# A change to a kernel

A Trainium2 kernel in Tile. Each change is traced through the code before it is run; then its result is given, and at the end why.

## The inputs

From the reference program:

~~~python
kernel_name = 'mk_metaformer_d2_conv_nchw256_5c52e0'
~~~

The reference program's inputs, by name, type and shape:

~~~text
x: float32 [4, 256, 32, 32]
L0_conv_qkv_w: float32 [512, 256]
L0_conv_qkv_b: float32 [512]
L0_conv_proj_w: float32 [256, 256]
L0_conv_proj_b: float32 [256]
L0_conv_pe_w: float32 [256, 1, 3, 3]
L0_conv_pe_b: float32 [256]
L0_conv_g1_w: float32 [128, 256]
L0_conv_g1_b: float32 [128]
L0_conv_g2_w: float32 [1, 128]
L0_conv_g2_b: float32 [1]
L0_ffn_router_w: float32 [8, 256]
L0_ffn_w1: float32 [8, 256, 256]
L0_ffn_b1: float32 [8, 256]
L0_ffn_w2: float32 [8, 256, 256]
L0_ffn_b2: float32 [8, 256]
L1_conv_A_log: float32 [256, 16]
L1_conv_D: float32 [256]
L1_conv_W_delta: float32 [256, 256]
L1_conv_b_delta: float32 [256]
L1_conv_W_B: float32 [256, 16]
L1_conv_W_C: float32 [256, 16]
L1_ffn_Wr: float32 [256, 8]
L1_ffn_br: float32 [8]
L1_ffn_ln_g: float32 [8, 256]
L1_ffn_ln_b: float32 [8, 256]
L1_ffn_W1: float32 [8, 256, 1024]
L1_ffn_b1: float32 [8, 1024]
L1_ffn_W2: float32 [8, 1024, 256]
L1_ffn_b2: float32 [8, 256]
~~~

## The kernel

This version passes the check below. Parts that the changes do not touch are left out, as marked.

~~~python
import math
from contextlib import ExitStack
from itertools import chain
import concourse.bass as bass
import concourse.tile as tile
from concourse import mybir
from concourse.bass import ts
from concourse.masks import make_identity
from concourse._compat import with_exitstack
F32 = mybir.dt.float32
F16 = mybir.dt.float16
BF16 = mybir.dt.bfloat16
# ... lines 13 to 17 left out
PSUM = bass.MemoryType.PSUM
P = 128
B = 4
C = 256
CT = C // P
HW = 32
L = HW * HW
# ... lines 25 to 34 left out
NS = 16
SCALE = KD ** -0.5
T = 256
# ... lines 38 to 41 left out
NUMBERS = 1152
W = C + 2
W0 = C + 3
FIRST, SECOND = (2 * (i + 1) * L // T + E - 1 for i in range(2))
# ... lines 46 to 48 left out
QS = 2.0 ** -10
# ... lines 50 to 57 left out
def metaformer(ctx: ExitStack, tc: tile.TileContext, t: dict, out: bass.AP):
    nc = tc.nc
    cons = ctx.enter_context(tc.tile_pool(name="cons", bufs=1))
    ident = cons.tile([P, P], F32, tag="ident", name="ident")
# ... lines 62 to 72 left out
    def load(pool, name, shape, src=None, eng=None):
        w = pool.tile(shape, F32, tag=name, name=name)
        (eng or nc.scalar).dma_start(w, t[name] if src is None else src)
        return w
    def load_rows(pool, name, cols):
        return load(pool, name, [P, CT, cols], t[name].rearrange("(c p) o -> p c o", p=P))
    def layer_norm_steps(dst, src, eps, room, psum, tag):
        sq = room("ln_sq")
        for h in range(NHALF):
            cols = ts(h, HALF)
# ... lines 83 to 94 left out
        ve, sd, r0, rr, rs = (room(f"ln_{i}") for i in ("ve", "sd", "r0", "rr", "rs"))
# ... lines 96 to 111 left out
    def layer_norm(dst, src, eps, pool, psum, tag):
        for _ in layer_norm_steps(dst, src, eps, lambda n: pool.tile([P, CT, L] if n == "ln_sq" else [P, NT], F32,
                                                                     tag=n, name=n), psum, tag):
            pass
    dram = ctx.enter_context(tc.tile_pool(name="slots", bufs=1, space=bass.MemoryType.DRAM))
# ... lines 117 to 127 left out
    with ExitStack() as st:
        wp = st.enter_context(tc.tile_pool(name="a_w", bufs=1))
# ... lines 130 to 136 left out
        pe_w = load(wp, "pe_w", [P, CT, 9])
        pe_b = load(wp, "pe_b", [P, CT])
        g1b = load(wp, "g1b", [P, 1])
        g2 = load(wp, "g2", [P, 1])
        g2b = load(wp, "g2b", [P, 1])
        nc.vector.tensor_scalar(bqk[:, 0:2], bqk[:, 0:2], QS, None, ALU.mult)
        drop = wp.tile([P, P], BF16, tag="drop", name="drop")
        nc.vector.tensor_scalar(drop, ident, -BIG * QS, None, ALU.mult)
# ... lines 145 to 163 left out
        p2 = st.enter_context(tc.tile_pool(name="a_p2", bufs=2))
# ... lines 165 to 180 left out
        class Group:
            def __init__(self, b, g):
                self.b, self.g = b, g
            def steps(self, pause=False):
# ... lines 185 to 188 left out
                for dst, i in ((self.q, g), (self.k, 2 + g)):
                    for h in range(NHALF):
# ... lines 191 to 195 left out
                        if dst is self.q:
                            nc.scalar.activation(dst[:, ts(h, HALF)], qp, AF.Identity, bias=bqk[:, i : i + 1],
                                                 scale=QS)
# ... lines 199 to 203 left out
                for h in range(NHALF):
                    tp = bank("ktp")
                    for i in range(4):
                        nc.tensor.transpose(tp[:, ts(i, P)], self.k[:, ts(h * 4 + i, P)], ident)
                    yield True
                    nc.scalar.copy(kT[:, ts(h, 4), :].rearrange("p a b -> p (a b)"), tp)
# ... lines 210 to 235 left out
                sd = p2.tile([P, NT, 4], F32, tag="sd", name="sd", bufs=1)
                nc.vector.tensor_tensor(sd, mo[:, 0], mo[:, 0], ALU.mult)
                nc.vector.tensor_tensor(sd, mo[:, 1], sd, ALU.subtract)
                nc.vector.tensor_scalar(sd, sd, 0.0, None, ALU.max)
                root = p2.tile([P, NT, 4], F32, tag="root", name="root", bufs=1)
                nc.vector.tensor_scalar(root.bitcast(I32), sd.bitcast(I32), 0.5, ROOT_BITS, ALU.mult, ALU.add)
                inv = p2.tile([P, NT, 4], F32, tag="inv", name="inv", bufs=1)
                nc.vector.reciprocal(inv, root)
                nc.vector.tensor_tensor(inv, inv, sd, ALU.mult)
                nc.vector.tensor_tensor(sd, root, inv, ALU.add)
                self.small = p2.tile([P, NT, 4], F32, tag="small", name="small")
                nc.vector.tensor_scalar(self.small, mo[:, 1], 100.0 * QS * QS, None, ALU.is_le)
                if pause:
# ... lines 249 to 252 left out
                nc.vector.scalar_tensor_tensor(t0, sd, half_z, mo[:, 0], ALU.mult, ALU.add)
                nc.vector.tensor_scalar(sd, sd, rate, None, ALU.mult)
                nc.vector.tensor_tensor(self.around[:, :, 0, 0, :], t0, sd, ALU.subtract)
                nc.vector.tensor_tensor(self.around[:, :, 1, 0, :], t0, sd, ALU.add)
                for e in range(2):
                    nc.vector.tensor_copy(self.around[:, :, e, 1, :], ends[:, e])
        class Image:
            def __init__(self, b):
                self.b, self.vT = b, [None, None]
            def values(self, g):
                b = self.b
                self.vT[g] = wk.tile([P, NT, P], F32, tag=f"vT{g}", name="vT")
                for r in range(NT // 4):
# ... lines 266 to 273 left out
                    nc.scalar.copy(self.vT[g][:, ts(r, 4), :].rearrange("p n c -> p (n c)"), vp)
                    yield False
            def taps(self, c):
# ... lines 277 to 279 left out
                for k in range(9):
                    nc.gpsimd.tensor_scalar(diag[:, k, :], ident, pe_w[:, c, k : k + 1], None, ALU.mult)
                yield None
                return diag
            def rest(self):
                b = self.b
                vpad = wk.tile([P, CT, HW + 2, HW + 2], F32, tag="vpad", name="vpad")
                nc.gpsimd.memset(vpad, 0.0)
                diag = yield from self.taps(0)
                for c in range(CT):
                    for h in range(NHALF):
# ... lines 291 to 295 left out
                        nc.scalar.activation(vpad[:, c, 1 + 16 * h : 17 + 16 * h, 1 : HW + 1],
                                             vp.rearrange("p (r w) -> p r w", w=HW), AF.Identity,
                                             bias=bv_col[:, c : c + 1])
                        yield False
                for c in range(CT):
                    if c:
                        diag = yield from self.taps(c)
                    for h in range(NHALF):
                        ap_ = bank("ap_")
                        for k in range(9):
                            ky, kx = divmod(k, 3)
                            nc.tensor.matmul(ap_, diag[:, k, :],
                                             vpad[:, c, 16 * h + ky : 16 * h + ky + 16, kx : kx + HW],
# ... lines 309 to 335 left out
        class Half:
            def __init__(self, i, b, g, a, n):
                self.i, self.b, self.g, self.a, self.n = i, b, g, a, n
                self.lane, self.m = i % 2, a * 2 + n
                self.sp, self.s = [], []
            def row(self, r):
                return self.s[r // 2][:, r % 2]
            def count_act(self, r, thr, u):
                junk = p2.tile([P, L], I8, tag="junk_a", name="junk_a", bufs=1)
                nc.scalar.activation(junk, self.row(r), AF.Sign, bias=thr, scale=-1.0, accum_out=u)
# ... lines 346 to 357 left out
            def scores(self, h):
                sp = [wide_ps("sp").rearrange("p (j k) -> p j k", j=2) for _ in range(2)]
# ... lines 360 to 363 left out
            def take(self, e):
                self.s.append(wk.tile([P, 2, L], F32, tag="s", name="s_n", bufs=8))
                for h in range(NHALF):
                    nc.scalar.copy(self.s[e][:, :, ts(h, HALF)], self.sp[h][e])
# ... lines 368 to 399 left out
            def mask(self, after):
                self.drops = []
                for r in range(4):
                    dr = wk.tile([P, L], BF16, tag=f"dr{self.n}{r}", name="dr", bufs=2 - self.n)
                    ins = nc.gpsimd.tensor_scalar(dr, self.row(r), self.last[:, r : r + 1], None, ALU.is_lt)
                    if r == 0 and after is not None:
# ... lines 406 to 437 left out
        class Pair:
            def __init__(self, halves, image):
                self.halves, self.image = halves, image
                self.b, self.g, self.a, self.group = halves[0].b, halves[0].g, halves[0].a, halves[0].group
            def weights(self, mp):
                group = self.group
                self.sT = [wide_ps("sT").rearrange("p (j m q) -> p j m q", j=2, m=2) for _ in range(2)]
# ... lines 445 to 454 left out
            def exps(self):
                self.ex = []
                for e in range(2):
                    self.ex.append(p2.tile([P, 2, 2, 2 * P], F32, tag="ex", name="ex", bufs=3))
                    nc.scalar.activation(self.ex[e], self.sT[e], AF.Exp, scale=SCALE / QS)
# ... lines 460 to 485 left out
        def plan(first, needed, steps, places=range(PLACES)):
            todo.append([first, needed, steps, False, places])
        for b in range(B):
            i = b * PER
            plan((i + 4) * PLACES + 3, i + 8, groups[b, 1].steps())
            plan((i + 8) * PLACES, i + 13, images[b].values(1))
            if b + 1 < B:
                plan((i + 12) * PLACES + 3, i + 16, groups[b + 1, 0].steps())
# ... lines 494 to 497 left out
        def beside(i, place=None):
            place_now[0] = place or 0
            while True:
                ready = [w for w in todo if w[0] <= i * PLACES + (place or 0) and (place is None or place in w[4])]
                w = next((w for w in todo if w[3]), None) or min(ready, key=lambda w: w[1], default=None)
                if w is None:
# ... lines 504 to 506 left out
                except StopIteration:
                    todo.remove(w)
                    if place is None:
                        return
                    w[3] = False
                if w[3] is not False:
                    return
        def due(i):
            while any(w[1] <= i for w in todo):
                beside(i)
# ... lines 517 to 521 left out
        def turn(i):
# ... lines 523 to 530 left out
            beside(i, 0)
# ... lines 532 to 548 left out
            beside(i, 1)
# ... lines 550 to 558 left out
            beside(i, 2)
# ... lines 560 to 573 left out
            beside(i, 3)
# ... lines 575 to 582 left out
            beside(i, 4)
# ... lines 584 to 594 left out
        def normed(b):
            x_in = wide("x_in")
            nc.sync.dma_start(x_in, image(b))
            yield from layer_norm_steps(x[b], x_in, 1e-6, lambda n: wide(n) if n == "ln_sq" else
# ... lines 599 to 612 left out
        def thresholds():
# ... lines 614 to 653 left out
            nc.scalar.activation(rate, zz, AF.Exp, scale=0.5)
# ... lines 655 to 662 left out
        with tc.manual_schedule():
            norms = [normed(b) for b in range(B)]
            gates = [gated(b) for b in range(B)]
            lead = [groups[0, 0].steps(pause=True), images[0].values(0)]
            def beside_norms():
                while lead[0] is not None:
                    went = next(lead[0], "end")
                    if went is None:
                        lead.append(lead.pop(0))
                        if lead[0] is None:
                            return
                    if went == "end":
                        lead[0] = None
                    if went is True:
# ... lines 677 to 683 left out
            for gate in gates:
                for _ in range(3):
                    next(gate, None)
                    beside_norms()
            while lead[0] is not None:
                beside_norms()
            aim, aim_lo, aim_hi, z, half_z, rate, ends = thresholds()
            for _ in lead[1]:
# ... lines 692 to 705 left out
    def attention_by_bits(st):
        wp = st.enter_context(tc.tile_pool(name="a_w", bufs=1))
# ... lines 708 to 713 left out
        bqk = load(wp, "bqk", [P, 4])
        bv_row = load(wp, "bv_row", [1, C])
        bv_col = load(wp, "bv_col", [P, CT])
        bproj = load(wp, "bproj", [P, CT])
        pe_w = load(wp, "pe_w", [P, CT, 9])
        pe_b = load(wp, "pe_b", [P, CT])
        g1b = load(wp, "g1b", [P, 1])
        g2 = load(wp, "g2", [P, 1])
        g2b = load(wp, "g2b", [P, 1])
        diag = wp.tile([P, CT, 9, P], F32, tag="diag", name="diag")
        for c in range(CT):
            for k in range(9):
                nc.gpsimd.tensor_scalar(diag[:, c, k, :], ident, pe_w[:, c, k : k + 1], None, ALU.mult)
# ... lines 727 to 733 left out
        p2 = st.enter_context(tc.tile_pool(name="a_p2", bufs=2))
        with tc.For_i(0, B, 1) as b:
            nc.sync.dma_start(xb, t["x"][bass.ds(b, 1)].rearrange("o (c p) n -> p (o c) n", p=P))
            layer_norm(xn, xb, 1e-6, wk, ps1, "m")
            vpad = wk.tile([P, CT, HW + 2, HW + 2], F32, tag="vpad", name="vpad")
            nc.gpsimd.memset(vpad, 0.0)
            for c in range(CT):
                for h in range(NHALF):
# ... lines 742 to 745 left out
                    nc.scalar.activation(
                        vpad[:, c, 1 + 16 * h : 17 + 16 * h, 1 : HW + 1],
                        vp.rearrange("p (r w) -> p r w", w=HW), AF.Identity, bias=bv_col[:, c : c + 1])
            vT = wk.tile([P, NT, C], F32, tag="vT", name="vT")
            for n in range(NT):
# ... lines 751 to 754 left out
                nc.scalar.copy(vT[:, n, :], vp)
            oT = wk.tile([P, NT, C], F32, tag="oT", name="oT")
            for g in range(2):
# ... lines 758 to 766 left out
                for j in range(4):
# ... lines 768 to 770 left out
                    for n in range(NT):
# ... lines 772 to 776 left out
                        nc.scalar.copy(s_n, sp)
# ... lines 778 to 805 left out
                    for n in range(NT):
# ... lines 807 to 810 left out
                        nc.scalar.activation(pr, s[n], AF.Exp, bias=top[:, one], scale=SCALE)
# ... lines 812 to 822 left out
                        for h in range(NHALF):
                            tp = ps1.tile([P, 4, P], F32, tag="tp", name="tp")
                            for i in range(4):
                                nc.tensor.transpose(tp[:, i, :], pr[:, ts(h * 4 + i, P)], ident)
                            nc.scalar.copy(pT[:, ts(h, 4), :], tp)
# ... lines 828 to 835 left out
            for c in range(CT):
                for h in range(NHALF):
                    ap_ = ps1.tile([P, HALF], F32, tag="m", name="ap_")
                    for k in range(9):
                        ky, kx = divmod(k, 3)
                        nc.tensor.matmul(ap_, diag[:, c, k, :],
                                         vpad[:, c, 16 * h + ky : 16 * h + ky + 16, kx : kx + HW],
                                         start=(k == 0), stop=False)
                    for i in range(4):
                        nc.tensor.matmul(ap_[:, ts(i, P)], oT[:, h * 4 + i, ts(c, P)], ident,
# ... lines 846 to 859 left out
    with tc.tile_pool(name="g_ps", bufs=1, space=PSUM) as pool_p, tc.tile_pool(name="g_sb", bufs=1) as pool_s:
# ... lines 861 to 871 left out
    rw1 = load(cons, "rw1", [P, CT, E], t["wr1"].rearrange("(c p) o -> p c o", p=P))
    brs = load(cons, "brs", [P, E], t["br1"][0].partition_broadcast(P))
    rw0 = load(cons, "rw0", [P, CT, E], t["rw0"].rearrange("(c p) o -> p c o", p=P))
# ... lines 875 to 877 left out
    slot = kept("slot", [2, NT], I32)
# ... lines 879 to 886 left out
    before = kept("before", [P])
# ... lines 888 to 905 left out
    class Tiles:
        def __init__(self, name, size):
            self.size = size
            self.expert = kept(f"{name}_expert", [size])
            self.which = rt.tile([1, 2, size], I32, tag=f"{name}_which", name=f"{name}_which")
        def fill(self, room, tiles, begun):
            ends, leap = room([E]), room([E])
            past, use, block = room([self.size, E]), room([self.size, E]), room([self.size])
# ... lines 914 to 929 left out
        def fill_in_phases(self, room, upto, psum, tag):
            V = PHASES * E
            both, ends, base, leap, past = (room([V]) for _ in range(5))
            pair, over = room([2]), room([1])
# ... lines 934 to 952 left out
            for _ in range(PHASES - 1):
# ... lines 954 to 957 left out
            for k in range(2):
                nc.tensor.matmul(rows[:, k], pair[:, k : k + 1].to_broadcast([P, P]), ident, start=True, stop=True)
# ... lines 960 to 963 left out
    def route(b, layer, tok, slot, space, psum, tag, keep_hots=None, keep_rank=None):
        used = 0
        def room(shape):
            nonlocal used
            size = math.prod(shape)
# ... lines 969 to 973 left out
        eq, hot1, hot2 = room([NT, E]), *(keep_hots or (room([NT, E]), room([NT, E])))
        red, m1, m2 = room([NT]), room([NT]), room([NT])
# ... lines 976 to 981 left out
        if layer == 0:
            nc.vector.tensor_reduce(m1, lg1, AX.X, ALU.max)
            nc.vector.tensor_tensor(lg1, lg1, m1.unsqueeze(2).to_broadcast(wide), ALU.subtract)
            nc.scalar.activation(lg1, lg1, AF.Exp)
# ... lines 986 to 1006 left out
        else:
            nc.vector.tensor_tensor(m2, m2, m1, ALU.subtract)
            nc.scalar.activation(m2, m2, AF.Exp)
        both, tote, keep, cum = room([NT, E]), room([E, NT]), room([E, NT]), room([E, NT])
# ... lines 1011 to 1019 left out
        place, pick, slotf = room([E, NT]), room([NT, E]), room([NT])
# ... lines 1021 to 1029 left out
        nc.vector.tensor_tensor_scan(cum.rearrange("p e n -> p (e n)"), keep.rearrange("p e n -> p (e n)"),
                                     tote.rearrange("p e n -> p (e n)"), 0.0, ALU.mult, ALU.add)
        nc.vector.tensor_tensor(place, place, cum, ALU.add)
        nc.vector.tensor_tensor(place, place, tote, ALU.subtract)
        rank = place if keep_rank is None else keep_rank
        nc.vector.tensor_tensor(rank, place, count.unsqueeze(2).to_broadcast([P, E, NT]), ALU.add)
        nc.vector.tensor_tensor(place, rank, region.unsqueeze(2).to_broadcast([P, E, NT]), ALU.add)
        nc.vector.tensor_tensor(count, count, cum[:, :, NT - 1], ALU.add)
# ... lines 1038 to 1047 left out
        more, tiles, left = room([E, BLOCKS]), room([E]), room([E])
        counts = count.unsqueeze(2).to_broadcast([P, E, BLOCKS])
        limits = marks.unsqueeze(1).to_broadcast([P, E, BLOCKS])
        if layer == 0:
# ... lines 1052 to 1054 left out
            if b == B - 1:
                every.fill_in_phases(room, tiles0, psum, tag)
        elif b == B - 2:
            nc.vector.tensor_tensor(more, counts, limits, ALU.is_ge)
            nc.vector.tensor_reduce(tiles, more, AX.X, ALU.add)
            ends = early.fill(room, tiles, done)
# ... lines 1061 to 1065 left out
        else:
# ... lines 1067 to 1070 left out
            ends = late.fill(room, tiles, done)
            nc.vector.tensor_scalar(extra, ends[0:1, E - 1 : E], USUAL - EARLY + 0.5, None, ALU.is_gt)
    def norm(b, layer, tok, pool, psum, tag, raw_tag, d):
        rw = (rw0, rw1)[layer]
        for h in range(NHALF):
            cols = ts(h, HALF)
            mean = psum.tile([P, HALF], F32, tag=tag, name="nm_mean")
            for c in range(CT):
                nc.tensor.matmul(mean, mean_w, x[b][:, c, cols], start=(c == 0), stop=(c == CT - 1))
            yield
            for c in range(CT):
                nc.vector.tensor_tensor(d[:, c, cols], x[b][:, c, cols], mean, ALU.subtract)
            yield
        var = pool.tile([P, NT], F32, tag="nm_var", name="nm_var")
        for r in range(NT // 2):
            tp = psum.tile([P, 2, C], F32, tag=tag, name="nm_tp")
            raw = psum.tile([P, HALF], F32, tag=raw_tag, name="raw")[:, : 2 * E].rearrange("p (n e) -> p n e", e=E)
            for i in range(2):
                n = 2 * r + i
                for c in range(CT):
                    nc.tensor.transpose(tp[:, i, ts(c, P)], d[:, c, ts(n, P)], ident)
# ... lines 1092 to 1095 left out
            nc.scalar.copy(tok[:, ts(r, 2), :C], tp)
            for i in range(2):
                n = 2 * r + i
                nc.scalar.activation(tp[:, i], tp[:, i], AF.Square, scale=C ** -0.5, accum_out=var[:, n : n + 1])
            yield
        ve, sd, r0, s1, s2 = (pool.tile([P, NT], F32, tag=f"nm_{i}", name=f"nm_{i}")
                              for i in ("ve", "sd", "r0", "s1", "s2"))
        def rsqrt(dst):
            yield
            nc.scalar.activation(sd, ve, AF.Sqrt)
            yield
            nc.vector.reciprocal(r0, sd)
            nc.vector.tensor_tensor(sd, r0, r0, ALU.mult)
            nc.vector.tensor_tensor(sd, sd, ve, ALU.mult)
            nc.vector.tensor_scalar(sd, sd, -0.5, 1.5, ALU.mult, ALU.add)
            nc.vector.tensor_tensor(dst, r0, sd, ALU.mult)
        nc.vector.tensor_scalar(ve, var, 1e-5, None, ALU.add)
        yield from rsqrt(s1)
# ... lines 1114 to 1124 left out
        yield from rsqrt(s2)
# ... lines 1126 to 1128 left out
            nc.scalar.mul(tok[:, n, :C], tok[:, n, :C], s2[:, n : n + 1])
        yield
    of_scans = ExitStack()
    sd = of_scans.enter_context(tc.tile_pool(name="s_d", bufs=2))
    sw = of_scans.enter_context(tc.tile_pool(name="s_c", bufs=1))
    bc_dram = ctx.enter_context(tc.tile_pool(name="s_dram", bufs=2, space=bass.MemoryType.DRAM))
    wd = load_rows(sw, "wd", C)
# ... lines 1136 to 1141 stand in the diff
            self.delta = sd.tile([P, CT, L], F32, tag="delta", name="delta")
            self.dx = sd.tile([P, CT, L], F32, tag="dx", name="dx")
            self.bc = bc_dram.tile([2 * NS, L], F32, tag="bc_d", name="bc_d")
        def steps(self, room, psum, tag):
            b = self.b
            xm = room("xm", [CT, L])
            sq = room("ln_sq", [CT, L])
            for h in range(NHALF):
                cols = ts(h, HALF)
                mean = psum.tile([P, HALF], F32, tag=tag, name="ln_mean")
                for c in range(CT):
                    nc.tensor.matmul(mean, mean_w, x[b][:, c, cols], start=(c == 0), stop=(c == CT - 1))
                yield
                for c in range(CT):
                    nc.vector.tensor_tensor(xm[:, c, cols], x[b][:, c, cols], mean, ALU.subtract)
                    nc.scalar.activation(sq[:, c, cols], xm[:, c, cols], AF.Square)
                yield
            ve, r0, rr, rs = (room(f"ln_{i}", [NT]) for i in ("ve", "r0", "rr", "rs"))
            for h in range(NHALF):
                var = psum.tile([P, HALF], F32, tag=tag, name="ln_var")[:, : NT // NHALF]
                for i in range(NT // NHALF):
                    n = h * (NT // NHALF) + i
                    for c in range(CT):
                        nc.tensor.matmul(var[:, i : i + 1], sq[:, c, ts(n, P)], mean_w[:, 0:1],
                                         start=(c == 0), stop=(c == CT - 1))
                yield
# ... lines 1168 to 1173 stand in the diff
                nc.vector.scalar_tensor_tensor(rr, rr, -0.5, ve, ALU.mult, ALU.mult)
                nc.vector.scalar_tensor_tensor(dst, rr, 1.5, src, ALU.add, ALU.mult)
            yield
            yield
            for h in range(NHALF):
                rb = psum.tile([P, HALF], F32, tag=tag, name="ln_rb")
                for i in range(HALF // P):
                    n = h * (HALF // P) + i
                    nc.tensor.matmul(rb[:, ts(i, P)], rs[:, n : n + 1].to_broadcast([P, P]), ident,
# ... lines 1183 to 1187 left out
            bc = room("sp", [CT, L])[: 2 * NS, 0]
            for h in range(NHALF):
                bp = psum.tile([P, HALF], F32, tag=tag, name="bp")[: 2 * NS]
                for k in range(CT):
                    nc.tensor.matmul(bp, wbc[:, k, :], xm[:, k, ts(h, HALF)],
                                     start=(k == 0), stop=(k == CT - 1))
                yield
                nc.scalar.copy(bc[:, ts(h, HALF)], bp)
                if h == NHALF - 1:
                    nc.sync.dma_start(self.bc, bc)
                yield
            parts = [(c, ts(h, HALF)) for c in range(CT) for h in range(NHALF)]
            v = room("sp", [CT, L])
            def lost(c, cols):
# ... lines 1202 to 1221 stand in the diff
                dx = self.dx[:, c, cols]
                nc.vector.tensor_tensor(dx, dx, v[:, c, cols], ALU.add)
                nc.vector.tensor_tensor(self.delta[:, c, cols], self.delta[:, c, cols], dx, ALU.add)
                yield
                yield
                nc.vector.tensor_tensor(dx, self.delta[:, c, cols], xm[:, c, cols], ALU.mult)
                nc.vector.scalar_tensor_tensor(x[b][:, c, cols], xm[:, c, cols], dsk[:, c : c + 1],
                                               x[b][:, c, cols], ALU.mult, ALU.add)
                yield
                yield
    def located(b, hots, rank, room):
        add, far = room([E, NT]), room([E, NT])
        pick, at = room([NT, E]), room([NT])
# ... lines 1235 to 1247 left out
    def fetched(b, y, halves):
        upto = (FIRST, SECOND, NTILE)[min(b, PHASES - 1)]
# ... lines 1250 to 1259 left out
    def completed(b, h, y, psum, tag):
        for c in range(CT):
            op = psum.tile([P, HALF], F32, tag=tag, name="op")
            for i in range(4):
                ins = nc.tensor.transpose(op[:, ts(i, P)], y[:, i, ts(c, P)], ident)
                if i == 0 and anchor[0] is not None:
                    tc.add_manual_dep(ins.ins, anchor[0].ins.name,
                                      mybir.DependencyInfo(mybir.DependencyClass.NoSync,
                                                           mybir.DependencyReason.DATA))
            yield
            xs = x[b][:, c, ts(h, HALF)]
            nc.vector.tensor_tensor(xs, op, xs, ALU.add)
            yield
# ... lines 1273 to 1278 stand in the diff
        b2 = wp.tile([P, E, C], F32, tag="b2_0", name="b2_0")
        nc.sync.dma_start(b2, t["b2_0"].rearrange("e d -> (e d)").partition_broadcast(P).rearrange(
            "p (e d) -> p e d", e=E))
        pw = st.enter_context(tc.tile_pool(name="m0_e", bufs=4))
        hots0, rank0 = [], []
        with ExitStack() as sr:
            pr = sr.enter_context(tc.tile_pool(name="r0_w", bufs=1))
            pd = sr.enter_context(tc.tile_pool(name="r0_b", bufs=2))
            ps_n = sr.enter_context(tc.tile_pool(name="r0_ps", bufs=3, space=PSUM))
            tokens = [pr.tile([P, NT, W0], F32, tag=f"tok{b}", name=f"tok{b}") for b in range(B)]
            scattered = nc.alloc_semaphore("scattered")
            for b in range(B):
# ... lines 1291 to 1294 left out
                for _ in norm(b, 0, tokens[b], pd, ps_n, "t", "t", d):
                    pass
                numbers = pr.tile([P, 1408], F32, tag="numbers", name="numbers")
                for _ in route(b, 0, tokens[b], here, numbers, ps_n, "t", hots0[b], rank0[b]):
# ... lines 1299 to 1309 left out
        ps_n = st.enter_context(tc.tile_pool(name="m0_ps_n", bufs=3, space=PSUM))
# ... lines 1311 to 1313 left out
        class Tile0:
            def __init__(self, i):
                self.i = i
# ... lines 1317 to 1320 left out
            def load(self):
                block = self.register(1, E * BLOCKS, [mybir.EngineType.SP])
                self.xs = pb.tile([P, T // P, W0], F32, tag="xs", name="xs", bufs=6)
                nc.sync.dma_start(self.xs, blocks_x[bass.ds(block, 1)].rearrange("o p a c -> p (o a) c"))
                e = self.register(0, E - 1, [mybir.EngineType.SP])
                self.w1 = pw.tile([P, CT, C], F32, tag="w1", name="w1")
                nc.sync.dma_start(self.w1, t["w1_0"][bass.ds(e, 1)].rearrange("o (c p) f -> p (o c) f", p=P))
                self.w2 = pw.tile([P, CT, C], F32, tag="w2", name="w2")
                nc.sync.dma_start(self.w2, t["w2_0"][bass.ds(e, 1)].rearrange("o (c p) f -> p (o c) f", p=P))
            def turned(self):
                tp = ps1.tile([P, CT, T], F32, tag="tp", name="tp")
                for a in range(T // P):
                    for c in range(CT):
                        nc.tensor.transpose(tp[:, c, ts(a, P)], self.xs[:, a, ts(c, P)], ident)
# ... lines 1335 to 1372 left out
        with tc.If(more_tiles > 0):
            for i in range(USUAL, NTILE):
                one_tile = Tile0(i)
                for step in ("load", "turned", "small", "hidden", "result", "store"):
                    getattr(one_tile, step)()
        preps = [Prep(0)]
        def room(name, shape):
            tag = "d" if name in ("xm", "ln_sq") else name
            return pb.tile([P, *shape], F32, tag=tag, name=name, bufs=1 if name == "sp" else None)
# ... lines 1382 to 1395 stand in the diff
                getattr(one_tile, step)()
# ... lines 1397 to 1403 stand in the diff
                pass
    anchor[0] = None
    nc.vector.memset(count, 0.0)
    nc.vector.memset(done, 0.0)
    def scatter(b):
        for n in range(NT):
# ... lines 1410 to 1412 left out
                    in_=tok[:, n], in_offset=None)
                yield
    with ExitStack() as st:
        wp = st.enter_context(tc.tile_pool(name="s_w", bufs=1))
        p1 = st.enter_context(tc.tile_pool(name="s_p1", bufs=1))
        p2 = st.enter_context(tc.tile_pool(name="s_p2", bufs=2))
# ... lines 1419 to 1449 stand in the diff
                self.da_c = p2.tile([P, L], F32, tag="da_c", name="da_c", bufs=3)
                nc.scalar.activation(grid(self.da_c), cols_flipped(self.prep.delta[:, self.c]), AF.Exp,
                                     scale=self.decay)
            def products(self, cum):
                nc.scalar.activation(self.prod[:, :HW, :], grid(cum), AF.Exp, scale=self.decay)
            def decays(self):
# ... lines 1456 to 1461 stand in the diff
            def add(self, view, eye=None, first=False, last=False):
                if first:
                    self.hp = [ps_h.tile([P, HALF], F32, tag="hp", name="hp") for h in range(NHALF)]
                for h in range(NHALF):
                    nc.tensor.matmul(self.hp[h], ident if eye is None else eye, view[:, ts(h, HW // NHALF), :],
                                     start=first, stop=last)
            def forth(self):
                rows = self.h0[:, 1 : HW + 1, :]
                nc.vector.tensor_tensor_scan(rows.rearrange("p r w -> p (r w)"), self.da, self.uu[:, 0], 0.0,
                                             ALU.mult, ALU.add)
                self.add(rows, eye=twice, first=True)
                self.gap = p2.tile([P, HW], F32, tag="gap", name="gap")
                nc.gpsimd.tensor_tensor(self.gap, self.h0[:, 2:, HW - 1], self.h0[:, :HW, HW - 1], ALU.subtract)
            def back(self):
                hs = p2.tile([P, L], F32, tag="h", name="h", bufs=3)
                nc.vector.tensor_tensor_scan(hs[:, ::-1], self.da[:, ::-1], self.uu[:, 0][:, ::-1], 0.0,
                                             ALU.mult, ALU.add)
                self.add(grid(hs))
            def come_in(self):
                self.come = p2.tile([P, HW], F32, tag="come", name="come")
                nc.vector.tensor_tensor_scan(self.come[:, ::-1], self.prod[:, HW:0:-1, HW - 1],
                                             self.gap[:, ::-1], 0.0, ALU.mult, ALU.add)
            def third(self):
                nc.gpsimd.tensor_tensor(grid(self.da_c), self.prod[:, :HW, :],
                                        self.come.unsqueeze(2).to_broadcast([P, HW, HW]), ALU.mult)
                self.add(grid(self.da_c), last=True)
            def columns(self):
                hs = p2.tile([P, L], F32, tag="h", name="h", bufs=3)
                nc.vector.tensor_tensor_scan(hs, self.da_c, self.uu[:, 1], 0.0, ALU.mult, ALU.add)
                half = HW // NHALF
                for h in range(NHALF):
                    nc.tensor.matmul(cols_flipped(self.hp[h]), ident, grid(hs)[:, :, ts(h, half)],
                                     start=False, stop=False)
            def output(self, y):
                for h in range(NHALF):
                    yc = p2.tile([P, HALF], F32, tag="yc", name="yc", bufs=4)
                    nc.vector.tensor_tensor(yc, self.hp[h], self.cb[:, ts(h, HALF)], ALU.mult)
                    nc.tensor.matmul(y[:, ts(h, HALF)], ident, yc, start=(self.s == 0), stop=(self.s == NS - 1))
            def finish(self, y):
                if self.s == NS - 1:
                    xs = x[self.b][:, self.c]
                    nc.vector.scalar_tensor_tensor(xs, y, 0.25, xs, ALU.mult, ALU.add)
        order = [(b, c, s) for b in range(B) for c in range(CT) for s in range(NS)]
        scans, steps, ys, cum = [], [], [], None
        def room(name, shape):
            return p1.tile([P, *shape], F32, tag=name, name=name)
        sending = iter(())
        def completing():
            yield
            for b in range(2, B):
                for h in range(NHALF):
                    y = room("numbers", [NUMBERS])[:, : 4 * C].rearrange("p (i c) -> p i c", c=C)
                    yield from fetched(b, {h: y}, (h,))
                    yield from pause(2)
                    yield from completed(b, h, y, ps_m, "hp")
        complete = completing()
        BEHIND = 8
        def routed(b):
            nonlocal sending
            yield from norm(b, 1, tok, p1, ps_m, "hp", "hp", p1.tile([P, CT, L], F32, tag="xm", name="nm_d"))
            yield from route(b, 1, tok, slot, p1.tile([P, NUMBERS], F32, tag="numbers", name="numbers"), ps_m, "hp")
            sending = scatter(b)
        def turn(k):
            nonlocal steps, cum
            if k > 1:
                scans[k - 2].finish(ys[k - 2])
            for step in steps:
                next(step, None)
            next(complete, None)
            if 0 <= k + 2 < len(order):
                b, c, s = order[k + 2]
                scans.append(Scan(preps[b], k + 2, c, s))
# ... lines 1534 to 1538 left out
            if 0 <= k + 1 < len(order):
                scans[k + 1].products(cum)
            if 0 <= k < len(order):
                b, c, s = order[k]
                if c == 0 and s == 0:
                    for left in (*steps, sending):
                        assert next(left, "end") == "end"
                    steps = []
                    if b + 1 < B:
                        preps.append(Prep(b + 1))
                if b > 0 and c * NS + s == 1:
                    steps.append(routed(b - 1))
                if b + 1 < B and c * NS + s == (BEHIND if b > 0 else 0):
                    steps.append(preps[b + 1].steps(room, ps_m, "hp"))
# ... lines 1553 to 1559 left out
            if k == NS * CT:
                assert next(complete, "end") == "end"
            if k > 0:
                scans[k - 1].output(ys[k - 1])
            if 0 <= k < len(order):
                scans[k].come_in()
                for step in steps:
                    next(step, None)
# ... lines 1568 to 1574 stand in the diff
        with tc.manual_schedule():
            for k in range(-2, len(order) + 1):
                turn(k)
            scans[-1].finish(ys[-1])
    of_scans.close()
    with ExitStack() as st:
        of_tiles = st.enter_context(ExitStack())
        pb = of_tiles.enter_context(tc.tile_pool(name="m1_b", bufs=2))
        blocks = slots_x.rearrange("(k a p) c -> k p a c", a=T // P, p=P)
        class Tile:
            def __init__(self, tiles, i, tag="xs", bufs=4):
                self.tiles, self.i = tiles, i
                self.xs = pb.tile([P, T // P, W], F32, tag=tag, name=tag, bufs=bufs)
# ... lines 1588 to 1594 left out
            def weights(self):
# ... lines 1596 to 1607 left out
                nc.sync.dma_start(self.b2, t["b2_1"][bass.ds(e, 1)].rearrange("o d -> (o d)").partition_broadcast(P))
            def inputs(self, ps_t):
                tp = ps_t.tile([P, CT, T], F32, tag="tp", name="tp")
                for a in range(T // P):
                    for c in range(CT):
                        nc.tensor.transpose(tp[:, c, ts(a, P)], self.xs[:, a, ts(c, P)], ident)
# ... lines 1614 to 1641 left out
        with ExitStack() as sa:
# ... lines 1643 to 1657 left out
            routing = chain(norm(b, 1, tok, pa, psa, "t", "raw", pa.tile([P, CT, L], F32, tag="nm_d", name="nm_d")),
                            route(b, 1, tok, slot, pa.tile([P, NUMBERS], F32, tag="numbers", name="numbers"), psa, "t"), scatter(b))
            for i in range(EARLY):
# ... lines 1661 to 1663 left out
                for _ in range(6):
# ... lines 1665 to 1678 left out
        with ExitStack() as sc:
# ... lines 1680 to 1686 left out
            for b in range(B):
                for h in range(NHALF):
                    y = ys[b * NHALF + h]
                    op = [ps_o.tile([P, 4, P], F32, tag=f"op{c}", name="op") for c in range(CT)]
                    for i in range(4):
# ... lines 1692 to 1695 left out
                        for c in range(CT):
                            nc.tensor.transpose(op[c][:, i], y[:, i, C + c * P : C + (c + 1) * P], ident)
# ... lines 1698 to 1701 left out
def _layout(i):
# ... lines 1703 to 1706 left out
    def cols(v):
# ... lines 1708 to 1718 left out
    a["bqk"] = cols(bqk.reshape(4 * P))
    a["wv"] = w[:, 2 * KD :].reshape(C, C).T
    a["bv_row"] = bias[:, 2 * KD :].reshape(1, C)
    a["bv_col"] = cols(bias[:, 2 * KD :].reshape(C))
    a["wproj"] = i["L0_conv_proj_w"].T
    a["bproj"] = cols(i["L0_conv_proj_b"])
    a["pe_w"] = i["L0_conv_pe_w"].reshape(CT, P, 9).transpose(1, 0, 2)
    a["pe_b"] = cols(i["L0_conv_pe_b"])
# ... lines 1727 to 1732 left out
    a["b1_0"] = cols(i["L0_ffn_b1"])
    a["w2_0"] = i["L0_ffn_w2"]
    a["b2_0"] = i["L0_ffn_b2"]
    a["a_log"] = i["L1_conv_A_log"].reshape(CT, P, NS).transpose(1, 0, 2)
    a["dskip"] = cols(i["L1_conv_D"])
    a["wd"] = i["L1_conv_W_delta"]
    a["bd"] = cols(i["L1_conv_b_delta"])
# ... lines 1740 to 1742 left out
    a["ln_g1"] = cols(i["L1_ffn_ln_g"])
    a["ln_b1"] = cols(i["L1_ffn_ln_b"])
    a["w1_1"] = i["L1_ffn_W1"]
    a["b1_1"] = cols(i["L1_ffn_b1"])
# ... lines 1747 to 1749 left out
def kernel(**inputs):
    import concourse.bacc as _bacc
    from concourse.bass_utils import run_bass_kernel_spmd as _run
# ... lines 1753 to 1761 left out
    return r.results[0]["out_0"].reshape(B, C, HW, HW)
~~~

## The check

Each version is built for the chip and then run in the instruction-level simulator with its race detector on. The run must end, and the outputs must be finite and agree with the reference within bounds. A version can fail by a data race, a semaphore race, a deadlock, NaN or inf, wrong values, a read of memory that it has not written, or a refusal by the build. The simulator fills memory that was never written with NaN and refuses most reads of bytes that still belong to an earlier tile. Tile gives a tile its slot at its first write; tiles of one tag take their slots in the order in which the code first writes them, while other ready work may be reordered; a deadlock over slots is found when the kernel is built. The race detector takes semaphore waits and drains, with what follows from them, as order. Queue order serves between TensorE's matmuls and transposes, except in the row-tile case below; on another engine it does not order a compute instruction's write after an earlier compute instruction's read, whatever the distance. It also counts as data races, when nothing orders them, two engines on one PSUM bank and 32-partition quadrant, reads included; two matmuls from different row tiles of one tiling mode into one bank and quadrant; and two Pool instructions in which different Q7 cores both read or both write the same 16 partitions, the cores being counted from each operand's start partition. A wait on an engine's compute instruction covers its earlier compute instructions. Most reads of SBUF or PSUM bytes last written under another tensor's name are refused, padding included.

## Change 1, to the kernel above

~~~diff
--- before.py
+++ after.py
@@ -1136,6 +1136,23 @@
     wbc = load_rows(sw, "wbc", 2 * NS)
     bd = load(sw, "bd", [P, CT])
     dsk = load(sw, "dskip", [P, CT])
+    am = load(sw, "a_log", [P, CT, NS])
+    nc.scalar.activation(am, am, AF.Exp)
+    nc.vector.tensor_scalar(am, am, -1.0, None, ALU.mult)
+    twice = sw.tile([P, P], F32, tag="twice", name="twice")
+    nc.vector.tensor_scalar(twice, ident, 2.0, None, ALU.mult)
+    inner = sw.tile([P, L], F32, tag="inner", name="inner")
+    nc.vector.memset(inner, 1.0)
+    nc.vector.memset(inner.rearrange("p (r w) -> p r w", w=HW)[:, :, 0:1], 0.0)
+    h0s = [sw.tile([P, HW + 2, HW], F32, tag=f"h0_{i}", name=f"h0_{i}") for i in range(2)]
+    prods = [sw.tile([P, HW + 1, HW], F32, tag=f"prod{i}", name=f"prod{i}") for i in range(2)]
+    for i in range(2):
+        nc.vector.memset(h0s[i][:, 0 :: HW + 1, :], 0.0)
+        nc.vector.memset(prods[i][:, HW, :], 0.0)
+    def cols_flipped(a):
+        return a.rearrange("p (r w) -> p w r", w=HW)[:, ::-1, :]
+    def grid(a):
+        return a.rearrange("p (r w) -> p r w", w=HW)
     class Prep:
         def __init__(self, b):
             self.b = b
@@ -1168,6 +1185,7 @@
                 nc.vector.tensor_scalar(ve[:, ts(h, NT // NHALF)], var, 1e-6, None, ALU.add)
                 if h == 0:
                     yield
+            yield
             nc.vector.tensor_scalar(r0.bitcast(I32), ve.bitcast(I32), -0.5, RSQRT_BITS, ALU.mult, ALU.add)
             for src, dst in ((r0, rs), (rs, r0), (r0, rs)):
                 nc.vector.tensor_tensor(rr, src, src, ALU.mult)
@@ -1202,20 +1220,19 @@
                 back = self.dx[:, c, cols]
                 nc.vector.tensor_scalar(back, v[:, c, cols], 1.0, 1.0, ALU.add, ALU.subtract)
                 nc.vector.tensor_tensor(back, v[:, c, cols], back, ALU.subtract)
-            for c, cols in parts:
+            for i, (c, cols) in enumerate(parts):
                 zp = psum.tile([P, HALF], F32, tag=tag, name="zp")
                 for k in range(CT):
                     nc.tensor.matmul(zp, wd[:, k, ts(c, P)], xm[:, k, cols], start=(k == 0), stop=(k == CT - 1))
+                if i:
+                    lost(*parts[i - 1])
                 yield
                 nc.scalar.activation(self.delta[:, c, cols], zp, AF.Relu, bias=bd[:, c : c + 1])
                 nc.scalar.activation(v[:, c, cols], zp, AF.Abs, bias=bd[:, c : c + 1])
+                nc.scalar.activation(v[:, c, cols], v[:, c, cols], AF.Exp, scale=-1.0)
                 yield
-            nc.scalar.activation(v, v, AF.Exp, scale=-1.0)
-            yield
-            yield
-            for part in parts:
-                lost(*part)
-                yield
+            lost(*parts[-1])
+            yield
             nc.scalar.activation(v, v, AF.Ln, bias=1.0)
             yield
             for c, cols in parts:
@@ -1273,6 +1290,20 @@
     def pause(times):
         for _ in range(times):
             yield
+    class Lead:
+        def __init__(self):
+            held = sd.tile([P, CT, L], F32, tag="delta", name="held")
+            self.bb, self.cum = held[:, 0], held[:, 1]
+            self.uu = sd.tile([P, CT, L], F32, tag="dx", name="lead_uu")
+        def steps(self, prep):
+            nc.sync.dma_start(self.bb, prep.bc[0].partition_broadcast(P))
+            nc.vector.tensor_tensor_scan(self.cum, inner, prep.delta[:, 0], 0.0, ALU.mult, ALU.add)
+            yield
+            nc.gpsimd.tensor_tensor(self.uu[:, 0], prep.dx[:, 0], self.bb, ALU.mult)
+            yield
+            nc.scalar.copy(grid(self.uu[:, 1]), cols_flipped(self.uu[:, 0]))
+            yield
+    lead = Lead()
     with ExitStack() as st:
         wp = st.enter_context(tc.tile_pool(name="m0_w", bufs=1))
         b1 = load(wp, "b1_0", [P, E, CT])
@@ -1382,14 +1413,14 @@
         def whole(b):
             y = [pb.tile([P, 4, C], F32, tag=f"y{h}", name="y", bufs=1) for h in range(NHALF)]
             yield from fetched(b, y, range(NHALF))
-            yield from pause(8)
+            yield from pause(24)
             for h in range(NHALF):
                 yield from completed(b, h, y[h], ps_n, "t")
         def places():
             for b in range(B):
                 yield from located(b, hots0[b], rank0[b], lambda shape: pb.tile(
                     [P, *shape], F32, tag=f"at{len(shape)}", name="at", bufs=4))
-        beside = [(2, places()), (FIRST, chain(whole(0), preps[0].steps(room, ps_n, "t"))), (SECOND, whole(1))]
+        beside = [(2, places()), (FIRST, chain(whole(0), preps[0].steps(room, ps_n, "t"), lead.steps(preps[0]))), (SECOND, whole(1))]
         for i in range(USUAL):
             one_tile = Tile0(i)
             for step in ("load", "small", "turned", "hidden", "result", "store"):
@@ -1397,7 +1428,7 @@
             anchor[0] = one_tile.last
             for first_tile, steps in beside:
                 if i >= first_tile - 1:
-                    for _ in range(4):
+                    for _ in range(6):
                         next(steps, None)
         for _, steps in beside:
             for _ in steps:
@@ -1419,31 +1450,15 @@
         ps_m = ps_h = st.enter_context(tc.tile_pool(name="s_ps_h", bufs=4, space=PSUM))
         ps_y = st.enter_context(tc.tile_pool(name="s_ps_y", bufs=1, space=PSUM))
         ps_d = st.enter_context(tc.tile_pool(name="s_ps_d", bufs=1, space=PSUM))
-        am = load(wp, "a_log", [P, CT, NS])
-        nc.scalar.activation(am, am, AF.Exp)
-        nc.vector.tensor_scalar(am, am, -1.0, None, ALU.mult)
-        twice = wp.tile([P, P], F32, tag="twice", name="twice")
-        nc.vector.tensor_scalar(twice, ident, 2.0, None, ALU.mult)
-        inner = wp.tile([P, L], F32, tag="inner", name="inner")
-        nc.vector.memset(inner, 1.0)
-        nc.vector.memset(inner.rearrange("p (r w) -> p r w", w=HW)[:, :, 0:1], 0.0)
-        h0s = [wp.tile([P, HW + 2, HW], F32, tag=f"h0_{i}", name=f"h0_{i}") for i in range(2)]
-        prods = [wp.tile([P, HW + 1, HW], F32, tag=f"prod{i}", name=f"prod{i}") for i in range(2)]
-        for i in range(2):
-            nc.vector.memset(h0s[i][:, 0 :: HW + 1, :], 0.0)
-            nc.vector.memset(prods[i][:, HW, :], 0.0)
-        def cols_flipped(a):
-            return a.rearrange("p (r w) -> p w r", w=HW)[:, ::-1, :]
-        def grid(a):
-            return a.rearrange("p (r w) -> p r w", w=HW)
         class Scan:
             def __init__(self, prep, k, c, s):
-                self.prep, self.b, self.c, self.s = prep, prep.b, c, s
+                self.prep, self.b, self.k, self.c, self.s = prep, prep.b, k, c, s
                 self.h0, self.prod = h0s[k % 2], prods[k % 2]
                 self.decay = am[:, c, s : s + 1]
             def rows(self):
-                self.bb = p2.tile([P, L], F32, tag="bb", name="bb")
-                nc.sync.dma_start(self.bb, self.prep.bc[self.s].partition_broadcast(P))
+                if self.k:
+                    self.bb = p2.tile([P, L], F32, tag="bb", name="bb")
+                    nc.sync.dma_start(self.bb, self.prep.bc[self.s].partition_broadcast(P))
                 self.cb = p2.tile([P, L], F32, tag="cb", name="cb", bufs=3)
                 nc.sync.dma_start(self.cb, self.prep.bc[NS + self.s].partition_broadcast(P))
             def column_decays(self):
@@ -1456,6 +1471,9 @@
                 self.da = ps_d.tile([P, L], F32, tag="da", name="da")
                 nc.scalar.activation(self.da, self.prep.delta[:, self.c], AF.Exp, scale=self.decay)
             def inputs(self):
+                if not self.k:
+                    self.uu = lead.uu
+                    return
                 self.uu = p2.tile([P, 2, L], F32, tag="uu", name="uu")
                 nc.gpsimd.tensor_tensor(self.uu[:, 0], self.prep.dx[:, self.c], self.bb, ALU.mult)
                 nc.scalar.copy(grid(self.uu[:, 1]), cols_flipped(self.uu[:, 0]))
@@ -1568,7 +1586,10 @@
                 next(complete, None)
             if 0 <= k + 2 < len(order) and order[k + 2][2] == 0:
                 b, c, _ = order[k + 2]
-                cum = p1.tile([P, L], F32, tag="cum", name="cum", bufs=2)
+                if k < 0:
+                    cum = lead.cum
+                    return
+                cum = p1.tile([P, L], F32, tag="cum", name="cum") if cum is lead.cum else lead.cum
                 nc.vector.tensor_tensor_scan(cum, inner, preps[b].delta[:, c], 0.0, ALU.mult, ALU.add)
             if 0 <= k < len(order):
                 scans[k].columns()
~~~

### Trace

1. The hunks, in order.
 - Hunk 1: `am`, `twice`, `inner`, `h0s`, `prods`, their memsets, and the helpers `cols_flipped` and `grid` appear in the pool `sw` (`bufs=1`), before class `Prep`.
 - Hunk 2: one more `yield` before the `r0` bit-trick in `Prep.steps`.
 - Hunk 3: `Exp` of `v` is done per part. `lost` for part i-1 is issued during part i. The last one follows the loop.
 - Hunk 4: new class `Lead`. It has `held` in pool `sd` tag `delta` and `lead_uu` in pool `sd` tag `dx`; `bb` and `cum` are views of `held`.
 - Hunks 5 and 6: `pause(24)`, `lead.steps(preps[0])` chained after `preps[0].steps`, and six advances per tile instead of four.
 - Hunk 7: the old setup is removed from `wp`. `Scan` gains `k`, and scan 0 skips its `bb` load.
 - Hunk 8: scan 0 takes `lead.uu` as its inputs.
 - Hunk 9: `cum` alternates between `lead.cum` and a single-slot tile in `p1`.

2. Hunk 1, definitions. `am` is loaded, then `Exp` on ScalarE, then negated on VectorE, all under one tile. `h0s[i][:, 0 :: HW + 1, :]` picks rows 0 and 33 of 34. `prods[i][:, HW, :]` is row 32 of 33. The shapes equal those of the removed block. `ident` is written in `cons` long before. Closed for values.

3. Hunk 1, space. The moved tiles per partition are: `am` 2*16*4 = 128 B, `twice` 512, `inner` 4096, `h0s` 2*34*32*4 = 8704, `prods` 2*33*32*4 = 8448. That is 21888 B now live during the layer-0 expert stage too. That stage's full pool list is partly left out (lines 1291 to 1313 and others), so the total cannot be formed. This remains a risk for H that no printed line settles.

4. Hunk 2 adds only a yield. For batch 0 the generator is drained by `for _ in steps` after the tiles. For later batches it must finish inside its image: `assert next(left, "end") == "end"` stands at c == 0, s == 0. The yields are counted in the next step.

5. Hunk 3, values. Does `lost` see `v` after the exponential? In trip i=0 nothing is lost; `v[part 0]` gets Abs then Exp. In trip i=1, `lost(*parts[0])` reads `v[part 0]`, already exponentiated, and writes `self.dx`. In trip i=3, `lost(parts[2])` runs, and after the loop `lost(*parts[-1])` covers part 3. Only then does `nc.scalar.activation(v, v, AF.Ln, bias=1.0)` overwrite `v`. Same arithmetic as before. For the yields, the tail loses two plus four and gains one, and hunk 2 adds one, so the generator gets shorter. The assertion closes no later than before.

6. Hunk 4, `Lead.steps` itself. `self.bb` is `held[:, 0]`, [P, 1024], filled by DMA from `prep.bc[0]`, which `nc.sync.dma_start(self.bc, bc)` wrote; Tile tracks that DRAM tile. `cum` is scanned from `inner` and `prep.delta[:, 0]`, both written. The Pool multiply has SBUF operands only. The copy reads `uu[:, 0]` and writes `uu[:, 1]` through `grid`, as `Scan.inputs` does. With CT = 2, `[P, CT, L]` has the shape of `[P, 2, L]`. Values closed.

7. Hunk 4, slots. `sd = ... tile_pool(name="s_d", bufs=2)` is unchanged, and `held` passes no `bufs`, so tag `delta` has two slots. Tiles of that tag, in order of first write:
 - `preps[0].delta`, by the Relu in `preps[0].steps`;
 - `held`, by the `bb` DMA or the `cum` scan in `lead.steps`;
 - `preps[1].delta`, by the Relu in `preps[1].steps`;
 - then the deltas of images 2 and 3.
 The third needs one of the first two to be finished. Which one ends in time?

8. End of `preps[0].delta`. Scans 0 to 31 belong to image 0, and each reads `self.prep.delta[:, self.c]` for `da` and `da_c` on ScalarE. Scan 31 is created at turn k = 29 by `order[k + 2]`, so its reads cannot be issued before turn 29. The tile is live through at least that turn.

9. End of `held`. Hunk 9 is run by hand over turns with `order[k + 2][2] == 0`.
 - k = -2: `cum = lead.cum`, return.
 - k = 14 (order 16, b=0, c=1): `cum is lead.cum`, so a `p1` tile.
 - k = 30 (order 32, b=1, c=0): `cum` is the `p1` tile, so `cum = lead.cum`, and a `tensor_tensor_scan` writes it from `preps[1].delta[:, 0]`.
 - k = 46: `p1`. k = 62: `lead.cum`. k = 78: `p1`. k = 94 (order 96, b=3): `lead.cum`. k = 110: `p1`.
 So `held` is written at turns 30, 62 and 94 and read by `products(cum)` up to turns near 110. A release depends on all accessors of the tile, so `held` keeps its slot almost to the end.

10. First write of `preps[1].delta`. At k = 0, `preps.append(Prep(b + 1))` runs, and since b = 0, `c*NS + s == 0` appends `preps[1].steps(...)`. Each step generator is advanced twice per turn by the printed loops. Before the first Relu lie four yields for the mean, two in the variance loop, the new one, one after the rsqrt loop and another after it, those of `rb` (partly left out), four of `bc`, and one in the part loop: some fifteen to twenty. That puts the Relu near turn 10. The exact turn is immaterial: it must precede the turn-32 assertion, and the scan at k = 30 reads `preps[1].delta`, so the write has to be issued before that read.

11. Could the write still wait for a slot and proceed? With `held` occupying one slot beyond turn 30, only the slot of `preps[0].delta` is left. The Relu is a ScalarE instruction in the `tc.manual_schedule()` order near turn 10. The reads that would free the slot are ScalarE `Exp` activations of later scans up to 31, behind it on the same in-order queue. The Relu waits for them and they stand behind the Relu.

12. Could the other slot free it instead? `held` is freed only after turn 94 and later, and its write at turn 30 reads `preps[1].delta`, the very tile that lacks a slot. That is a second cycle, independent of the engine queue. No printed line gives `held` another pool or tag.

13. Tag `dx`, for comparison. `lead.uu` is read by scan 0's `forth`, `back` and `columns`, around turn 0. `preps[1].dx` is first written by `lost` at the second part or in left-out lines, after the first Relu near turn 10. That slot is free by then, so `dx` closes.

14. Hunks 5 and 6 only change pacing: `lead.steps` comes after all of `preps[0].steps` in the chain, and leftovers are drained. Hunks 7 and 8 are consistent: scan 0 never sets `bb` and `inputs` returns before reading it. Besides the choice of a `cum` tile and its scan, which `lead.steps` has already issued, the early `return` at k = -2 skips only work guarded by `0 <= k`, as far as printed. `cum` in `p1` as one slot is reused at turns 14, 46 and so on, after its readers.

15. Weighing. The layer-0 space growth cannot be totalled and is only possible. The slot cycle of steps 7 to 12 follows from printed lines on every schedule: three tiles of tag `delta` must be live together in two slots. A build-time finding of a cycle over slots is the forecast.

Verdict before the run: it deadlocks (chance of passing: 6 in 100).

### Result

The version deadlocked.

~~~text
DeadlockException: Deadlock detected!
Tile delta_24964 (needed by I-25462, InstActivation from kernel.py::1230) is waiting for a slot of tag 'delta' (without tag= or offset=, a tile's tag is its name) of pool 's_d' (bufs=2); all of that tag's slots are held by delta_22737, held_21740.
Tile cb_25516 (needed by I-25517, InstDMACopy from kernel.py::1463) is waiting for a slot of tag 'cb' (without tag= or offset=, a tile's tag is its name) of pool 's_p2' (bufs=3); all of that tag's slots are held by cb_25370, cb_25419, cb_25470.
If the tiles on a line above must be live at the same time, raise bufs= for their tag or give some of them another tag.
  line 1780, in kernel: with tile.TileContext(nc) as tc:
~~~

## Trying a fix

Steps 7 to 12 found this: delta_24964 is the new image's `delta`, and delta_22737 and held_21740 fill the two slots of tag `delta` in `s_d`; the `cb` line likely follows. Only `cum` outlives `Lead.steps`, so it needs its own place; `bb` may keep the passing slot.

~~~diff
--- before.py
+++ after.py
@@ -1294,5 +1294,6 @@
         def __init__(self):
             held = sd.tile([P, CT, L], F32, tag="delta", name="held")
-            self.bb, self.cum = held[:, 0], held[:, 1]
+            self.bb = held[:, 0]
+            self.cum = sw.tile([P, L], F32, tag="lead_cum", name="lead_cum")
             self.uu = sd.tile([P, CT, L], F32, tag="dx", name="lead_uu")
         def steps(self, prep):
~~~

`held` now ends with the Pool multiply in `Lead.steps`, so `preps[1].delta` gets its slot. `lead_cum` takes 4096 bytes per partition; in the scans that equals the slot `cum` lost in `p1`. The layer-0 stage grows by 4096 bytes beyond the 21888 already moved there, a total the printed lines do not settle. A fault hidden behind the deadlock is also possible; both risks look moderate. Chance of passing: 80 in 100.

The patched version passed the check.

The run confirms the cure in the simulator, not on a chip: with `lead.cum` in `sw` the build orders the program, and the layer-0 space suffices. The patch leaves tag `cb` at `bufs=3`, so the `cb` line did follow from the `delta` line. No order is added; the price is 4096 bytes per partition. The cause's "Only `cum` outlives `Lead.steps`" holds for the views of `held` alone: `self.uu = lead.uu` shows that `lead_uu` outlives it too, but scan 0 is its last user.

## Why change 1 failed

Tiles of one tag that must be live together may not outnumber its `bufs`, and a tile stays live until the last use of any view taken from it. The message gives the first half; the patched run bears out the second, since it moves only the long-lived view out of `held`. Before the change, tag `delta` held only the images' own tiles, at most two of them live together, and `cum` had two slots of its own in `p1`.

On a chip. The build stops while the instructions are being ordered, so no program exists and nothing reaches a chip.

The trace in hindsight. Steps 7 to 12 decided it, with step 9 giving the turns that keep `held` alive.

Step 10 is false in one count: "two in the variance loop, the new one". Each of the two trips yields once and h == 0 yields again, so the loop has three, and the new one makes four. The printed yields before the Relu are then 4 + 4 + 2 + 4 + 1 = 15, with those around `rb` left out, so "fifteen to twenty" stands.

Step 15's "on every schedule" claims more than steps 7 to 12 show: step 11 rests on the order under `tc.manual_schedule()`, in which the Relu stands before the later `Exp` reads.

Step 3's space doubt rested on left-out pools. The patched version keeps those 21888 B in `sw`, adds 4096 B for `lead_cum`, and builds. The turn of the Relu also rested partly on left-out lines.

To carry over. When a long-lived buffer is drawn from a rotating tag, alone or packed into one tile with a short-lived one, follow every later reuse of each view to its last turn, then count the tiles of that tag that must be live together against `bufs`.
